# A change to a kernel

A Trainium2 kernel in raw Bass. Each change is traced through the code before it is run; then its result is given, and at the end why.

## The inputs

From the reference program:

~~~python
kernel_name = 'mk_macaron_d1_jaxref_r8_de7a00'
~~~

The reference program's inputs, by name, type and shape:

~~~text
L0_attn_x: float32 [8, 256, 128]
L0_attn_w_q: float32 [128, 128]
L0_attn_w_k: float32 [128, 128]
L0_attn_w_v: float32 [128, 128]
L0_attn_w_o: float32 [128, 128]
L0_ffn_Wg: float32 [128, 8]
L0_ffn_bg: float32 [8]
L0_ffn_W1: float32 [8, 128, 512]
L0_ffn_b1: float32 [8, 512]
L0_ffn_W2: float32 [8, 512, 128]
L0_ffn_b2: float32 [8, 128]
L0_ffn_gamma: float32 [128]
L0_ffn_beta: float32 [128]
~~~

## The kernel

This version passes the check below. Parts that the changes do not touch are left out, as marked.

~~~python
from contextlib import ExitStack
import concourse.bass as bass
import numpy as np
from concourse import mybir
F32 = mybir.dt.float32
F32R = mybir.dt.float32r
U32 = mybir.dt.uint32
ALU = mybir.AluOpType
ACT = mybir.ActivationFunctionType
AX = mybir.AxisListType
P = 128
BATCH, SEQ, D = 8, 256, 128
HEADS, HD = 16, 8
EXPERTS, HID = 8, 512
LN_EPS = 1e-5
TOKENS = BATCH * SEQ
TILES = TOKENS // P
GROUP = 512
GROUPS = TOKENS // GROUP
GT = GROUP // P
CH = HID // P
BT = SEQ // P
HG = 4
SLOT = P // HG
TU = 16
SU = 8
SCALE = HD ** -0.5
SMALL = 9
M0, M1 = 6, 7
class Steps:
    def __init__(self, base):
        self.base, self.n = base, 0
    def up(self):
        self.n += 1
        return 1
# ... lines 36 to 43 stand in the diff
            return ctx.enter_context(nc.sbuf_tensor(name, shape, dt))
        def sem(name):
            return ctx.enter_context(nc.semaphore(name))
        ps = ctx.enter_context(nc.psum_tensor("ps", [P, 8, 512], F32))
        gate_rows = nc.dram_tensor("gate_rows", [2 * GROUPS, EXPERTS, GROUP], F32, kind="Internal").ap()
        x_tok = sb("x_tok", [P, TILES, D])
# ... lines 50 to 53 left out
        ident = sb("ident", [P, P])
# ... lines 55 to 62 left out
        wa_hi = sb("wa_hi", [P, 6, P], F32R)
        wa_lo = sb("wa_lo", [P, 6, P], F32R)
        sel_r = sb("sel_r", [P, 4, HG, P], F32R)
# ... lines 66 to 100 left out
        prob = stage[:, :].rearrange("p (u n) -> p u n", u=TU)
        qk4 = ring_hi[:, :].rearrange("p (s g m n) -> p s g m n", s=2, g=HG, m=2)
        ax_hi = x_hi[:, 0:512].rearrange("p (s n) -> p s n", s=2)
        ax_lo = x_lo[:, 0:512].rearrange("p (s n) -> p s n", s=2)
        rot_hi = x_hi[:, 512:1536].rearrange("p (s m n) -> p s m n", s=2, m=2)
        rot_lo = x_lo[:, 512:1536].rearrange("p (s m n) -> p s m n", s=2, m=2)
        qs4 = ring_lo[:, 1024:2048].rearrange("p (g n) -> p g n", g=HG)
        shift = ring_lo[:, 2048:3072]
        shift_v = shift.rearrange("p (t h c) -> p t h c", t=BT, h=HEADS)
        yt_hi = ring_lo[:, 3072:3328]
        yt_lo = ring_lo[:, 3328:3584]
        t_cos = bcast[:, 0:512].rearrange("p (m n) -> p m n", m=2)
        t_sin = bcast[:, 512:1024].rearrange("p (m n) -> p m n", m=2)
        rot = bcast[:, 1024:1536].rearrange("p (m n) -> p m n", m=2)
        y4 = bcast[:, 1536:2560].rearrange("p (g n) -> p g n", g=HG)
        y_tok = bcast[:, 2560:2816].rearrange("p (t n) -> p t n", t=BT)
        v4 = ring_g[:, :].rearrange("p (s t h c) -> p s t h c", s=2, t=BT, h=HEADS)
# ... lines 118 to 130 left out
        gt_filled, gt_copied, gt_stored, base_filled = (
            sem("gt_filled"), sem("gt_copied"), sem("gt_stored"), sem("base_filled"))
# ... lines 133 to 139 left out
        qk_filled, cos_done, qks_filled, sin_done, rot_ready = (
            sem("qk_filled"), sem("cos_done"), sem("qks_filled"), sem("sin_done"), sem("rot_ready"))
        v_filled, v_ready, sel_filled, qk4_ready = sem("v_filled"), sem("v_ready"), sem("sel_filled"), sem("qk4_ready")
        s_filled, max_done, shift_ready = sem("s_filled"), sem("max_done"), sem("shift_ready")
        qs_filled, qs_ready = sem("qs_filled"), sem("qs_ready")
        t_filled, exp_done = sem("t_filled"), sem("exp_done")
        pv_filled, y4_ready, yq_filled, y_ready = sem("pv_filled"), sem("y4_ready"), sem("yq_filled"), sem("y_ready")
        yt_filled, ythi_done, yt_ready, o_filled, att_done = (
            sem("yt_filled"), sem("ythi_done"), sem("yt_ready"), sem("o_filled"), sem("att_done"))
        stored = sem("stored")
        block = ctx.enter_context(nc.Block())
        def tiles(g, n=GT):
            return bass.ds(g * n, n)
        @block.sync
        def _(sp):
# ... lines 155 to 162 left out
            def store_x(g):
                sp.wait_ge(x_done, GROUPS + g + 1)
                sp.dma_start(out[tiles(g), :, :].rearrange("t p d -> p t d"),
                             x_tok[:, tiles(g), :]).then_inc(stored, 16)
# ... lines 167 to 208 left out
        def _(gp):
# ... lines 210 to 226 left out
            def low_rotated(b, p):
                gp.wait_ge(rot_hi_done, b + 1)
                gp.tensor_tensor(rot_lo[:, p, :, :], rot, rot_hi[:, p, :, :].bitcast(F32),
                                 ALU.subtract).then_inc(rot_ready, 1)
# ... lines 231 to 296 left out
        def _(pe):
            def pass3(out_ap, wh, wl, vh, vl, start=True, stop=True):
                pe.matmul(out_ap, wh, vh, start=start, stop=False)
                pe.matmul(out_ap, wh, vl, start=False, stop=False)
                return pe.matmul(out_ap, wl, vh, start=False, stop=stop)
            def transpose_x(n, bank=M0):
                pe.wait_ge(ln_done, n + 1)
                for t in range(GT):
                    mm = pe.transpose(ps[:, bank, t * P:(t + 1) * P], xn[:, t, :], ident[:, :])
                mm.then_inc(xt_filled, 1)
            def router(n, bank=M1):
                pe.wait_ge(xt_copied, n + 1)
                for t in range(GT):
                    mm = pe.matmul(ps[:, bank, t * EXPERTS:(t + 1) * EXPERTS], x_t[:, t * P:(t + 1) * P],
                                   wg_sb[:, :], start=True, stop=True)
                mm.then_inc(logits_filled, 1)
            def transpose_gates(n, bank=M1):
                pe.wait_ge(gates_ready, n + 1)
                for t in range(GT):
                    mm = pe.transpose(ps[0:EXPERTS, bank, t * P:(t + 1) * P], gates[:, t, :], ident[:, :])
                mm.then_inc(gt_filled, 1)
            def base(n, g):
# ... lines 319 to 322 left out
                pe.matmul(ps[:, M0, :], ident_r[:, :], x_lo[:, cols], start=False, stop=True).then_inc(base_filled, 1)
# ... lines 324 to 336 left out
            def down(n, e):
# ... lines 338 to 340 left out
                for c in range(CH):
                    pe.wait_ge(lo_done, s * CH + c + 1)
                    w = slice(c * P, (c + 1) * P)
                    mm = pass3(ps[:, 4 + e % 2, :], w_hi[:, 1, e, w], w_lo[:, 1, e, w],
                               g_hi[:, e % 2, c, :], g_lo[:, e % 2, c, :], c == 0, c == CH - 1)
                mm.then_inc(down_filled, 1)
            def transpose_out(n, bank=M1):
                pe.wait_ge(acc_done, EXPERTS * (n + 1))
                for t in range(GT):
                    mm = pe.transpose(ps[:, bank, t * P:(t + 1) * P], acc[:, t * P:(t + 1) * P], ident[:, :])
                mm.then_inc(tail_filled, 1)
            def a_transpose_x(b):
                pe.wait_ge(a_ln_done, b + 1)
# ... lines 354 to 387 stand in the diff
                    down(n, e)
                    if e == 0 and not (isinstance(g, int) and g == 0):
# ... lines 390 to 392 left out
                    if e + 2 < EXPERTS:
                        up(n, g, e + 2, first)
# ... lines 395 to 407 left out
            def first_head():
                transpose_x(0)
                pe.wait_ge(small_loaded, 16 * SMALL)
                router(0)
# ... lines 412 to 415 left out
            def second_head():
                pe.wait_ge(gt_copied, GROUPS + 1)
# ... lines 418 to 618 stand in the diff
                    batch(2 * i + 2, 0)
# ... lines 620 to 631 stand in the diff
            body(0, 0, first=True)
            with pe.Fori(1, GROUPS - 1) as g:
# ... lines 634 to 642 left out
        def _(act):
            def copy_x(n, g, bank=M0):
                act.wait_ge(xt_filled, n + 1)
                act.activation(x_t[:, :], ps[:, bank, :], ACT.Copy)
                act.activation(x_hi[:, bass.ds(g * GROUP, GROUP)], ps[:, bank, :], ACT.Copy).then_inc(xt_copied, 1)
            def copy_gates(n, bank=M1):
                act.wait_ge(gt_filled, n + 1)
                if not (isinstance(n, int) and n == 0):
                    act.wait_ge(gt_stored, 16 * n)
                act.activation(gates_t[:, :], ps[0:EXPERTS, bank, :], ACT.Copy).then_inc(gt_copied, 1)
# ... lines 653 to 663 left out
            def a_copy_x(b, p):
                act.wait_ge(a_xt_filled, b + 1)
                act.activation(ax_hi[:, p, :], ps[:, M1, 0:SEQ], ACT.Copy).then_inc(a_xhi_done, 1)
            def body(phase, g, last=False):
                n = phase * GROUPS + g
                for e in range(EXPERTS):
# ... lines 670 to 673 left out
                    if not last:
                        if e == 3:
                            copy_x(n + 1, g + 1)
                        if e == 6:
# ... lines 678 to 750 stand in the diff
                    batch(2 * i + 2, 0)
                batch(5, 1)
# ... lines 753 to 759 stand in the diff
            copy_x(0, 0)
            gelu(0, 0)
            copy_gates(0)
            gelu(0, 1)
# ... lines 764 to 770 stand in the diff
            gelu(GROUPS, 1)
            body(1, 0)
# ... lines 773 to 776 left out
        def _(vec):
# ... lines 778 to 796 left out
            def norm_in(g, n, stats_part=True, apply_part=True):
                if stats_part:
                    norm_stats(lambda t: x_tile(g, t, GT), GT, pre_norm, n)
                if apply_part:
                    norm_apply(lambda t: xn[:, t, :], lambda t: x_tile(g, t, GT), GT, pre_norm, n)\
                        .then_inc(ln_done, 1)
            def low_x(n, g, bank=M0):
                vec.wait_ge(xt_copied, n + 1)
                cols = bass.ds(g * GROUP, GROUP)
                vec.tensor_tensor(x_lo[:, cols], ps[:, bank, :], x_hi[:, cols].bitcast(F32),
                                  ALU.subtract).then_inc(xlo_done, 1)
            def gating(n, first_part=True, second_part=True, bank=M1):
                iota_b = iota_sb[:, :].unsqueeze(1).broadcast_to([P, GT, EXPERTS])
                if first_part:
                    at = Steps(n * GATE_STEPS)
                    vec.wait_ge(logits_filled, n + 1)
                    vec.tensor_tensor(logits[:, :, :], ps[:, bank, 0:GT * EXPERTS].rearrange("p (t e) -> p t e", t=GT),
                                      bg_sb[:, :].unsqueeze(1).broadcast_to([P, GT, EXPERTS]),
                                      ALU.add).then_inc(gate_steps, at.up())
                    vec.wait_ge(gate_steps, at.now())
# ... lines 817 to 819 left out
                    op.then_inc(gate_steps, at.up())
                    vec.wait_ge(gate_steps, at.now())
                    vec.tensor_tensor(gap, top[:, :, 1], top[:, :, 0], ALU.subtract).then_inc(gap_ready, 1)
                    for t in range(GT):
                        op = vec.max_index(top_at[:, t, :], top[:, t, :], logits[:, t, :])
                    op.then_inc(gate_steps, at.up())
                    vec.wait_ge(gate_steps, at.now())
                    vec.tensor_copy(top_f[:, :, :], top_at[:, :, 0:2]).then_inc(gate_steps, at.up())
                    vec.wait_ge(gate_steps, at.now())
# ... lines 829 to 832 left out
                if second_part:
                    at = Steps(n * GATE_STEPS + 4)
                    vec.wait_ge(e2_ready, n + 1)
                    vec.tensor_scalar(share2[:, :], e2, 1.0, None, ALU.add).then_inc(gate_steps, at.up())
                    vec.wait_ge(gate_steps, at.now())
                    vec.reciprocal(share1, share2[:, :]).then_inc(gate_steps, at.up())
                    vec.wait_ge(gate_steps, at.now())
                    vec.tensor_tensor(share2[:, :], e2, share1, ALU.mult).then_inc(gate_steps, at.up())
                    vec.tensor_tensor(pick1[:, :, :], pick1[:, :, :],
                                      share1.unsqueeze(2).broadcast_to([P, GT, EXPERTS]), ALU.mult)
                    vec.wait_ge(gate_steps, at.now())
                    vec.tensor_tensor(gates[:, :, :], gates[:, :, :],
                                      share2[:, :].unsqueeze(2).broadcast_to([P, GT, EXPERTS]),
                                      ALU.mult).then_inc(gate_steps, at.up())
                    vec.wait_ge(gate_steps, at.now())
                    vec.tensor_tensor(gates[:, :, :], gates[:, :, :], pick1[:, :, :], ALU.add).then_inc(gates_ready, 1)
                    assert 4 + at.n == GATE_STEPS
            def scale_out(n, e):
# ... lines 851 to 857 left out
                if e == 0:
# ... lines 859 to 862 left out
                    vec.tensor_tensor(acc[:, :], ps[:, M0, :], tmp[:, 0, :], ALU.add).then_inc(acc_done, 1)
            def low_g(n, e):
                s = n * EXPERTS + e
                for c in range(CH):
                    vec.wait_ge(gelu_done, s * CH + c + 1)
                    vec.tensor_tensor(g_lo[:, e % 2, c, :], g_full[:, c, :], g_hi[:, e % 2, c, :].bitcast(F32),
                                      ALU.subtract).then_inc(lo_done, 1)
# ... lines 870 to 886 left out
            def a_norm(b, stats_part=True, apply_part=True):
                if stats_part:
                    norm_stats(lambda t: x_tile(b, t, BT), BT, att_norm, b)
                if apply_part:
                    norm_apply(lambda t: xn[:, t, :], lambda t: x_tile(b, t, BT), BT, att_norm, b)\
                        .then_inc(a_ln_done, 1)
            def a_low_x(b, p):
# ... lines 894 to 906 stand in the diff
                    vec.wait_ge(rot_ready, b)
                vec.tensor_tensor(rot, t_cos, t_sin, ALU.add).then_inc(rot_sum, 1)
                vec.wait_ge(rot_sum, b + 1)
# ... lines 910 to 920 stand in the diff
                    vec.wait_ge(att_loaded, 32)
                    vec.tensor_copy(sel_r[:, :, :, :].rearrange("p a g m -> p (a g m)"), sel_raw)\
# ... lines 923 to 926 left out
                if e == 2:
                    a_norm(0, stats_part=False)
                    wa_flat = wa_hi[:, :, :].rearrange("p a m -> p (a m)")
                    vec.tensor_copy(wa_flat, wa_raw).then_inc(att_split, 1)
                    vec.wait_ge(att_split, 2)
                    vec.tensor_tensor(wa_lo[:, :, :].rearrange("p a m -> p (a m)"), wa_raw,
                                      wa_flat.bitcast(F32), ALU.subtract).then_inc(att_split, 1)
                if e == 3:
                    a_norm(1, apply_part=False)
                if e == 4:
# ... lines 937 to 948 stand in the diff
                    scale_out(n, e)
                    if e == 5 and not last:
                        gating(n + 1, second_part=False)
# ... lines 952 to 955 left out
                    if first and e + 4 < EXPERTS:
                        split_high(e + 4)
                    behind = not (isinstance(g, int) and g == 0)
# ... lines 959 to 962 left out
                    if not last:
                        if e == 1:
                            if first:
                                for later in x_loaded[1:]:
                                    vec.wait_ge(later, 16)
                            norm_in(g + 1, n + 1, apply_part=False)
                        if e == 2:
                            norm_in(g + 1, n + 1, stats_part=False)
                        if e == 4:
                            low_x(n + 1, g + 1)
                        if e == 5:
                            gating(n + 1, first_part=False)
# ... lines 975 to 981 stand in the diff
                elif last:
                    finish(g, n)
            def first_head():
                norm_in(0, 0)
                split_high(0)
                low_x(0, 0)
# ... lines 988 to 990 left out
                gating(0)
                split_high(3)
# ... lines 993 to 999 stand in the diff
                vec.wait_ge(yq_filled, 2 * b + t + 1)
                heads = ps[:, M1 - t, :].rearrange("p (h c) -> p h c", h=HEADS)
                if t == 1 or not (isinstance(b, int) and b == 0):
                    vec.wait_ge(y_ready, 2 * b + t)
                vec.reciprocal(rden[:, :], heads[:, :, HD]).then_inc(rden_ready, 1)
                vec.wait_ge(rden_ready, 2 * b + t + 1)
# ... lines 1006 to 1060 stand in the diff
                maxima(0, 1)
                a_norm(2, apply_part=False)
                maxima(0, 2)
                a_norm(2, stats_part=False)
                maxima(0, 3)
                vec.wait_ge(shift_zeroed, 1)
                negate(0, 0)
                maxima(0, 4, 5, 6, 7)
                negate(0, 1)
                batch(0, 0, tail=False)
# ... lines 1071 to 1073 left out
                batch(5, 1, norm=False)
                batch(6, 0, project_next=False, norm=False)
# ... lines 1076 to 1088 stand in the diff
                body(0, g)
            body(0, GROUPS - 1, last=True)
# ... lines 1091 to 1097 left out
def shape_constants():
    pair = np.arange(HD // 2, dtype=np.float32)
# ... lines 1100 to 1107 left out
    parts = ((0, 2), (1,), (0, 1), (2,))
# ... lines 1109 to 1118 left out
def kernel(L0_attn_x, L0_attn_w_q, L0_attn_w_k, L0_attn_w_v, L0_attn_w_o, L0_ffn_Wg, L0_ffn_bg, L0_ffn_W1,
# ... lines 1120 to 1122 left out
    def rows(a):
# ... lines 1124 to 1149 left out
~~~

## The check

Each version is built for the chip and then run in the instruction-level simulator with its race detector on. The run must end, and the outputs must be finite and agree with the reference within bounds. A version can fail by a data race, a semaphore race, a deadlock, NaN or inf, wrong values, a read of memory that it has not written, or a refusal by the build. The simulator fills memory that was never written with NaN and refuses most reads of bytes that still belong to an earlier tile.

## Change 1, to the kernel above

~~~diff
--- before.py
+++ after.py
@@ -36,8 +36,12 @@
     def now(self):
         return self.base + self.n
 GATE_STEPS = 8
-CLOCK_UNITS = (0, 2, 4, 9, 10, 12)
-START_SCORES, START_SCORES_T = 1, 1
+STEPS = 8
+MAX_BUF, EXP_BUF = 1, 2
+EXP_BANK = 2 * MAX_BUF
+HEAD_X, HEAD_R = 0, 1
+KEEP_STEPS = ()
+START_SCORES = 1
 def build(nc, x, w1, w2, wg, bg, b1, b2, gamma, beta, watt, rope, sel, ones_at, eye, iota8, out):
     with ExitStack() as ctx:
         def sb(name, shape, dt=F32):
@@ -354,34 +358,34 @@
                 for t in range(BT):
                     mm = pe.transpose(ps[:, M1, t * P:(t + 1) * P], xn[:, t, :], ident[:, :])
                 mm.then_inc(a_xt_filled, 1)
-            def project(p, first_w):
+            def project(p, first_w, bank):
                 for m in range(2):
-                    mm = pass3(ps[:, M0, m * SEQ:(m + 1) * SEQ], wa_hi[:, first_w + m, :], wa_lo[:, first_w + m, :],
+                    mm = pass3(ps[:, bank, m * SEQ:(m + 1) * SEQ], wa_hi[:, first_w + m, :], wa_lo[:, first_w + m, :],
                                ax_hi[:, p, :], ax_lo[:, p, :])
                 return mm
-            def qk(b, p):
+            def qk(b, p, bank=M1):
                 pe.wait_ge(a_xlo_done, b + 1)
-                project(p, 0).then_inc(qk_filled, 1)
-            def qk_swapped(b, p):
+                project(p, 0, bank).then_inc(qk_filled, 1)
+            def qk_swapped(b, p, bank=M1):
                 pe.wait_ge(cos_done, b + 1)
-                project(p, 2).then_inc(qks_filled, 1)
-            def values(b, p):
+                project(p, 2, bank).then_inc(qks_filled, 1)
+            def values(b, p, bank=M1):
                 for t in range(BT):
                     rows = slice(t * P, (t + 1) * P)
-                    mm = pass3(ps[:, M0, rows], ax_hi[:, p, rows], ax_lo[:, p, rows], wa_hi[:, 4, :], wa_lo[:, 4, :])
+                    mm = pass3(ps[:, bank, rows], ax_hi[:, p, rows], ax_lo[:, p, rows], wa_hi[:, 4, :], wa_lo[:, 4, :])
                 mm.then_inc(v_filled, 1)
             def start_attention(e):
                 if e == 3:
                     a_transpose_x(0)
                 if e == 5:
                     pe.wait_ge(att_split, 3)
-                    qk(0, 0)
+                    qk(0, 0, M0)
                     a_transpose_x(1)
                 if e == 6:
-                    qk_swapped(0, 0)
+                    qk_swapped(0, 0, M0)
                 if e == 7:
                     pe.wait_ge(sin_done, 1)
-                    qk(1, 1)
+                    qk(1, 1, M0)
             def body(phase, g, first=False, last=False):
                 n = phase * GROUPS + g
                 for e in range(EXPERTS):
@@ -418,201 +422,184 @@
                 up(GROUPS, 0, 0)
                 base(GROUPS, 0)
                 up(GROUPS, 0, 1)
-            def place(b, p, g):
+            def place(b, p, g, bank):
                 if g == 0:
                     pe.wait_ge(rot_ready, b + 1)
                 for m in range(2):
-                    o = ps[:, M1 - g % 2, m * SEQ:(m + 1) * SEQ]
+                    o = ps[:, bank, m * SEQ:(m + 1) * SEQ]
                     pe.matmul(o, sel_r[:, 2 * m, g, :], rot_hi[:, p, m, :], start=True, stop=False)
                     mm = pe.matmul(o, sel_r[:, 2 * m + 1, g, :], rot_lo[:, p, m, :], start=False, stop=True)
                 mm.then_inc(sel_filled, 1)
             def keep_clock(bank, times):
                 for _ in range(times):
                     pe.matmul(ps[:, bank, :], ident_r[:, :], sel_r[:, 0, :, :], start=True, stop=True)
-            def scores(b, p, *us):
+            def scores_part(p, u, gg):
+                pair, t, jp = u // 4, u // 2 % 2, (u + 1) % 2
+                for jj in range(2):
+                    r = slice(SLOT * (2 * jp + jj), SLOT * (2 * jp + jj + 1))
+                    mm = pe.matmul(ps[:, 2 * (u % MAX_BUF) + jj, gg * SEQ:(gg + 1) * SEQ],
+                                   qk4[r, p, 2 * pair + gg, 0, t * P:(t + 1) * P],
+                                   qk4[r, p, 2 * pair + gg, 1, :], start=True, stop=True)
+                return mm
+            def scores_t_part(p, v, gg):
+                pair, t, jp = v // 4, v // 2 % 2, v % 2
+                g = 2 * pair + gg
+                for jj in range(2):
+                    r = slice(SLOT * (2 * jp + jj), SLOT * (2 * jp + jj + 1))
+                    mm = pe.matmul(ps[:, EXP_BANK + 2 * (v % EXP_BUF) + jj, gg * SEQ:(gg + 1) * SEQ],
+                                   qk4[r, p, g, 1, t * P:(t + 1) * P], qs4[r, g, :], start=True, stop=True)
+                return mm
+            def scores_free(b, u):
+                pe.wait_ge(max_done, SU * b + u + 1)
+                if u % 4 == 0:
+                    pe.wait_ge(qk4_ready, 4 * b + 2 * (u // 4) + 2)
+            def first_scores(*us):
                 for u in us:
-                    pair, t, jp = u // 4, u // 2 % 2, u % 2
-                    pe.wait_ge(max_done, SU * b + u + 1)
-                    if u % 4 == 0:
-                        pe.wait_ge(qk4_ready, 4 * b + 2 * pair + 2)
-                    if isinstance(b, int) and b == 0:
-                        keep_clock(2 * (u % 2), START_SCORES)
-                    for gg in range(2):
-                        for jj in range(2):
-                            r = slice(SLOT * (2 * jp + jj), SLOT * (2 * jp + jj + 1))
-                            mm = pe.matmul(ps[:, 2 * (u % 2) + jj, gg * SEQ:(gg + 1) * SEQ],
-                                           qk4[r, p, 2 * pair + gg, 0, t * P:(t + 1) * P],
-                                           qk4[r, p, 2 * pair + gg, 1, :], start=True, stop=True)
-                    mm.then_inc(s_filled, 1)
-            def place_shifted(b, p, pair):
+                    scores_free(0, u)
+                    keep_clock(2 * (u % MAX_BUF), START_SCORES)
+                    scores_part(0, u, 0)
+                    scores_part(0, u, 1).then_inc(s_filled, 1)
+            def step(b, p, v, scores_next):
+                q = 1 - p
+                if scores_next:
+                    scores_free(b + 1, v)
+                if v % 4 == 0:
+                    pe.wait_ge(qs_ready, 2 * b + v // 4 + 1)
+                pe.wait_ge(exp_done, STEPS * b + v + 1)
+                if v in KEEP_STEPS:
+                    keep_clock(EXP_BANK + 2 * (v % EXP_BUF), 1)
+                scores_t_part(p, v, 0)
+                if scores_next:
+                    scores_part(q, v, 0)
+                scores_t_part(p, v, 1).then_inc(t_filled, 1)
+                if scores_next:
+                    scores_part(q, v, 1).then_inc(s_filled, 1)
+            def place_shifted(b, p, pair, bank=M0):
                 pe.wait_ge(shift_ready, 2 * b + pair + 1)
                 for gg in range(2):
                     g = 2 * pair + gg
                     at = gg * SEQ
-                    pe.matmul(ps[:, M1 - pair, at:at + SEQ], sel_r[:, 0, g, :], rot_hi[:, p, 0, :],
+                    pe.matmul(ps[:, bank, at:at + SEQ], sel_r[:, 0, g, :], rot_hi[:, p, 0, :],
                               start=True, stop=False, skip_group_check=True)
-                    pe.matmul(ps[:, M1 - pair, at:at + SEQ], sel_r[:, 1, g, :], rot_lo[:, p, 0, :],
+                    pe.matmul(ps[:, bank, at:at + SEQ], sel_r[:, 1, g, :], rot_lo[:, p, 0, :],
                               start=False, stop=False, skip_group_check=True)
                     for t in range(BT):
-                        mm = pe.matmul(ps[:, M1 - pair, at + t * P:at + (t + 1) * P],
+                        mm = pe.matmul(ps[:, bank, at + t * P:at + (t + 1) * P],
                                        shift[:, t * 512 + g * P:t * 512 + (g + 1) * P], ident_r[:, :],
                                        start=False, stop=(t == BT - 1), skip_group_check=True)
                 mm.then_inc(qs_filled, 1)
-            def scores_t(b, p, *us):
-                for u in us:
-                    pair, t, j = u // 8, u // 4 % 2, u % 4
-                    pe.wait_ge(exp_done, TU * b + u + 1)
-                    if u % 8 == 0:
-                        pe.wait_ge(qs_ready, 2 * b + pair + 1)
-                    first = isinstance(b, int) and b == 0
-                    keep_clock(4 + u % 2, START_SCORES_T if first else int(u in CLOCK_UNITS))
-                    r = slice(SLOT * j, SLOT * (j + 1))
-                    for gg in range(2):
-                        g = 2 * pair + gg
-                        mm = pe.matmul(ps[:, 4 + u % 2, gg * SEQ:(gg + 1) * SEQ],
-                                       qk4[r, p, g, 1, t * P:(t + 1) * P], qs4[r, g, :], start=True, stop=True)
-                    mm.then_inc(t_filled, 1)
-            def weigh(b, p, pair, *parts):
-                if 0 in parts:
-                    pe.wait_ge(exp_done, TU * b + 8 * pair + 8 + 2)
-                for part in parts:
-                    gg, t = part // 2, part % 2
-                    for j in range(4):
-                        h = 4 * (2 * pair + gg) + j
-                        mm = pe.matmul(ps[SLOT * j:SLOT * (j + 1), M0 + pair, gg * SEQ:(gg + 1) * SEQ],
-                                       v4[:, p, t, h, :], prob[:, 8 * pair + 4 * t + j, gg * SEQ:(gg + 1) * SEQ],
-                                       start=(t == 0), stop=(t == BT - 1))
-                if 3 in parts:
-                    mm.then_inc(pv_filled, 1)
+            def weigh(b, p, pair):
+                pe.wait_ge(exp_done, STEPS * b + 4 * pair + 4 + EXP_BUF)
+                for gg in range(2):
+                    for t in range(BT):
+                        for j in range(4):
+                            h = 4 * (2 * pair + gg) + j
+                            mm = pe.matmul(ps[SLOT * j:SLOT * (j + 1), M0 + pair, gg * SEQ:(gg + 1) * SEQ],
+                                           v4[:, p, t, h, :], prob[:, 8 * pair + 4 * t + j, gg * SEQ:(gg + 1) * SEQ],
+                                           start=(t == 0), stop=(t == BT - 1))
+                mm.then_inc(pv_filled, 1)
             def turn_y(b, t):
                 pe.wait_ge(y4_ready, 2 * b + 2)
                 for g in range(HG):
                     mm = pe.transpose(ps[:, M1 - t, g * P:(g + 1) * P], y4[:, g, t * P:(t + 1) * P], ident[:, :])
                 mm.then_inc(yq_filled, 1)
-            def transpose_y(b):
+            def transpose_y(b, bank=M0):
                 pe.wait_ge(y_ready, 2 * b + 2)
                 for t in range(BT):
-                    mm = pe.transpose(ps[:, M1, t * P:(t + 1) * P], y_tok[:, t, :], ident[:, :])
+                    mm = pe.transpose(ps[:, bank, t * P:(t + 1) * P], y_tok[:, t, :], ident[:, :])
                 mm.then_inc(yt_filled, 1)
-            def project_out(b):
+            def project_out(b, bank=M0):
                 pe.wait_ge(yt_ready, b + 1)
                 for t in range(BT):
                     rows = slice(t * P, (t + 1) * P)
-                    mm = pass3(ps[:, M1, rows], yt_hi[:, rows], yt_lo[:, rows], wa_hi[:, 5, :], wa_lo[:, 5, :])
+                    mm = pass3(ps[:, bank, rows], yt_hi[:, rows], yt_lo[:, rows], wa_hi[:, 5, :], wa_lo[:, 5, :])
                 mm.then_inc(o_filled, 1)
             def batch(b, p, tail=True, place_next=True, project_next=True):
                 q, last = 1 - p, not place_next
-                if place_next:
-                    if tail:
-                        pe.wait_ge(att_done, b)
-                    pe.wait_ge(qs_ready, 2 * b + 1)
-                    place(b + 1, q, 0)
+                step(b, p, 0, place_next)
+                if last:
+                    pe.wait_ge(v_ready, BATCH)
                 if tail:
-                    pe.wait_ge(y4_ready, 2 * b - 1)
-                else:
-                    pe.wait_ge(v_ready, 1)
-                if place_next:
-                    place(b + 1, q, 1)
-                scores_t(b, p, 0, 1)
-                if place_next:
-                    scores(b + 1, q, 0)
-                    place(b + 1, q, 2)
-                place_shifted(b, p, 1)
-                scores_t(b, p, 2)
-                if place_next:
-                    scores(b + 1, q, 1)
-                    pe.wait_ge(qs_ready, 2 * b + 2)
-                    place(b + 1, q, 3)
-                scores_t(b, p, 3)
+                    weigh(b - 1, q, 1)
+                if place_next:
+                    place(b + 1, q, 2, M0)
+                step(b, p, 1, place_next)
+                if tail:
+                    turn_y(b - 1, 0)
                 if place_next:
                     pe.wait_ge(qk4_ready, 4 * b + 7)
                 else:
-                    pe.wait_ge(att_done, b)
+                    pe.wait_ge(y4_ready, 2 * b)
+                    transpose_x(GROUPS, HEAD_X)
+                place_shifted(b, p, 1)
+                step(b, p, 2, place_next)
+                if tail:
+                    pe.wait_ge(qs_ready, 2 * b + 2)
+                    turn_y(b - 1, 1)
+                if place_next:
+                    if tail:
+                        pe.wait_ge(y_ready, 2 * b - 1)
+                    place(b + 1, q, 3, M1)
+                step(b, p, 3, place_next)
+                if last:
+                    router(GROUPS, HEAD_R)
                 if project_next:
+                    pe.wait_ge(qk4_ready, 4 * b + 8)
                     a_transpose_x(b + 2)
-                scores_t(b, p, 4)
-                if place_next:
-                    scores(b + 1, q, 2)
-                    pe.wait_ge(qk4_ready, 4 * b + 8)
-                scores_t(b, p, 5)
+                if tail:
+                    transpose_y(b - 1)
+                step(b, p, 4, place_next)
+                if tail:
+                    project_out(b - 1)
                 if project_next:
                     qk(b + 2, p)
-                if tail:
-                    weigh(b - 1, q, 1, 0)
-                scores_t(b, p, 6)
-                if tail:
-                    weigh(b - 1, q, 1, 1)
-                if place_next:
-                    scores(b + 1, q, 3)
-                scores_t(b, p, 7)
+                step(b, p, 5, place_next)
                 if project_next:
                     qk_swapped(b + 2, p)
                 if tail:
-                    weigh(b - 1, q, 1, 2)
-                if place_next:
-                    scores(b + 1, q, 4)
-                if tail:
-                    weigh(b - 1, q, 1, 3)
-                scores_t(b, p, 8)
-                if tail:
-                    turn_y(b - 1, 0)
-                if last:
-                    transpose_x(GROUPS, 2)
-                scores_t(b, p, 9)
+                    pe.wait_ge(att_done, b + 1)
+                if place_next:
+                    place_shifted(b + 1, q, 0)
+                step(b, p, 6, place_next)
+                if place_next:
+                    pe.wait_ge(qs_ready, 2 * b + 3)
+                weigh(b, p, 0)
                 if project_next:
                     pe.wait_ge(sin_done, b + 3)
                 if place_next:
                     values(b + 1, q)
-                    scores(b + 1, q, 5)
-                scores_t(b, p, 10)
-                if place_next:
+                step(b, p, 7, place_next)
+                if project_next:
                     pe.wait_ge(v_ready, b + 2)
-                if tail:
-                    turn_y(b - 1, 1)
-                if place_next:
-                    scores(b + 1, q, 6)
-                    if tail:
-                        pe.wait_ge(y_ready, 2 * b - 1)
-                    place_shifted(b + 1, q, 0)
-                scores_t(b, p, 11)
-                if place_next:
-                    pe.wait_ge(qs_ready, 2 * b + 3)
-                if tail:
-                    transpose_y(b - 1)
+                    place(b + 2, p, 0, M1)
+                    pe.wait_ge(y4_ready, 2 * b + 1)
+                    place(b + 2, p, 1, M0)
                 if last:
-                    router(GROUPS, 3)
-                weigh(b, p, 0, 0)
-                if place_next:
-                    scores(b + 1, q, 7)
-                scores_t(b, p, 12)
-                weigh(b, p, 0, 1)
-                if tail:
-                    project_out(b - 1)
-                scores_t(b, p, 13)
-                weigh(b, p, 0, 2, 3)
-                scores_t(b, p, 14, 15)
-                if last:
-                    transpose_gates(GROUPS, 3)
+                    transpose_gates(GROUPS, HEAD_R)
             def attention():
-                place(0, 0, 0)
-                qk_swapped(1, 1)
+                place(0, 0, 0, M1)
+                qk_swapped(1, 1, M0)
                 pe.wait_ge(sin_done, 2)
-                place(0, 0, 1)
+                place(0, 0, 1, M0)
                 transpose_out(GROUPS - 1, 3)
                 pe.wait_ge(qk4_ready, 1)
-                place(0, 0, 2)
-                scores(0, 0, 0)
+                place(0, 0, 2, M1)
+                first_scores(0)
                 pe.wait_ge(qk4_ready, 2)
-                place(0, 0, 3)
+                place(0, 0, 3, M0)
                 pe.wait_ge(post_ready, GROUPS)
-                scores(0, 0, 1)
+                first_scores(1)
                 pe.wait_ge(ones_set, 1)
                 pe.wait_ge(qk4_ready, 4)
-                values(0, 0)
-                scores(0, 0, 2, 3, 4)
+                values(0, 0, M0)
+                first_scores(2, 3, 4)
                 pe.wait_ge(shift_zeroed, 1)
-                place_shifted(0, 0, 0)
-                scores(0, 0, 5, 6, 7)
+                place_shifted(0, 0, 0, M1)
+                first_scores(5, 6, 7)
+                pe.wait_ge(qs_ready, 1)
+                place(1, 1, 0, M1)
+                pe.wait_ge(v_ready, 1)
+                place(1, 1, 1, M0)
                 batch(0, 0, tail=False)
                 with pe.Fori(0, 2) as i:
                     batch(2 * i + 1, 1)
@@ -620,12 +607,12 @@
                 batch(5, 1)
                 batch(6, 0, project_next=False)
                 batch(7, 1, place_next=False, project_next=False)
-                pe.wait_ge(att_done, BATCH)
-                weigh(BATCH - 1, 1, 1, 0, 1, 2, 3)
+                pe.wait_ge(y4_ready, 2 * BATCH - 1)
+                weigh(BATCH - 1, 1, 1)
                 turn_y(BATCH - 1, 0)
                 turn_y(BATCH - 1, 1)
-                transpose_y(BATCH - 1)
-                project_out(BATCH - 1)
+                transpose_y(BATCH - 1, M1)
+                project_out(BATCH - 1, M1)
             pe.wait_ge(eye_loaded, 16)
             pe.wait_ge(eye_split, 1)
             first_head()
@@ -678,73 +665,74 @@
                             copy_gates(n + 1)
                     elif phase == 0 and e in (3, 5):
                         a_copy_x(e // 2 - 1, e // 2 - 1)
-            def copy_values(b, p):
+            def copy_values(b, p, bank=M1):
                 act.wait_ge(v_filled, b + 1)
                 act.activation(v4[:, p, :, :, 0:HD],
-                               ps[:, M0, 0:SEQ].rearrange("p (t h c) -> p t h c", t=BT, h=HEADS),
+                               ps[:, bank, 0:SEQ].rearrange("p (t h c) -> p t h c", t=BT, h=HEADS),
                                ACT.Copy).then_inc(v_ready, 1)
-            def copy_placed(b, p, g):
+            def copy_placed(b, p, g, bank):
                 act.wait_ge(sel_filled, 4 * b + g + 1)
-                act.activation(qk4[:, p, g, :, :], ps[:, M1 - g % 2, :].rearrange("p (m n) -> p m n", m=2),
+                act.activation(qk4[:, p, g, :, :], ps[:, bank, :].rearrange("p (m n) -> p m n", m=2),
                                ACT.Identity, bias=shift_row[:, :]).then_inc(qk4_ready, 1)
-            def copy_shifted(b, pair):
+            def copy_shifted(b, pair, bank=M0):
                 act.wait_ge(qs_filled, 2 * b + pair + 1)
                 act.activation(qs4[:, 2 * pair:2 * pair + 2, :],
-                               ps[:, M1 - pair, :].rearrange("p (g n) -> p g n", g=2), ACT.Copy).then_inc(qs_ready, 1)
-            def exps(b, *us):
-                for u in us:
-                    act.wait_ge(t_filled, TU * b + u + 1)
-                    act.activation(prob[:, u, :], ps[:, 4 + u % 2, :], ACT.Exp, scale=SCALE).then_inc(exp_done, 1)
+                               ps[:, bank, :].rearrange("p (g n) -> p g n", g=2), ACT.Copy).then_inc(qs_ready, 1)
+            def exps(b, v):
+                at = EXP_BANK + 2 * (v % EXP_BUF)
+                act.wait_ge(t_filled, STEPS * b + v + 1)
+                act.activation(prob[:, 2 * v:2 * v + 2, :], ps[:, at:at + 2, :], ACT.Exp, scale=SCALE)\
+                    .then_inc(exp_done, 1)
             def copy_weighed(b, pair):
                 act.wait_ge(pv_filled, 2 * b + pair + 1)
                 act.activation(y4[:, 2 * pair:2 * pair + 2, :],
                                ps[:, M0 + pair, :].rearrange("p (g n) -> p g n", g=2), ACT.Copy).then_inc(y4_ready, 1)
-            def copy_y(b):
+            def copy_y(b, bank=M0):
                 act.wait_ge(yt_filled, b + 1)
-                act.activation(yt_hi, ps[:, M1, 0:SEQ], ACT.Copy).then_inc(ythi_done, 1)
+                act.activation(yt_hi, ps[:, bank, 0:SEQ], ACT.Copy).then_inc(ythi_done, 1)
             def batch(b, p, tail=True, place_next=True, project_next=True):
                 q, last = 1 - p, not place_next
-                if place_next:
-                    copy_placed(b + 1, q, 0)
-                    copy_placed(b + 1, q, 1)
-                exps(b, 0, 1)
-                if place_next:
-                    copy_placed(b + 1, q, 2)
+                exps(b, 0)
+                if tail:
+                    copy_weighed(b - 1, 1)
+                if place_next:
+                    copy_placed(b + 1, q, 2, M0)
+                exps(b, 1)
+                if last:
+                    copy_x(GROUPS, 0, HEAD_X)
                 copy_shifted(b, 1)
                 exps(b, 2)
                 if place_next:
-                    copy_placed(b + 1, q, 3)
+                    copy_placed(b + 1, q, 3, M1)
                 exps(b, 3)
                 if project_next:
                     a_copy_x(b + 2, p)
-                exps(b, 4, 5, 6, 7)
-                if tail:
-                    copy_weighed(b - 1, 1)
-                exps(b, 8)
-                if last:
-                    copy_x(GROUPS, 0, 2)
-                exps(b, 9)
-                if place_next:
-                    copy_values(b + 1, q)
-                exps(b, 10)
-                if place_next:
-                    copy_shifted(b + 1, 0)
-                exps(b, 11)
                 if tail:
                     copy_y(b - 1)
-                exps(b, 12, 13)
+                exps(b, 4)
+                exps(b, 5)
+                if place_next:
+                    copy_shifted(b + 1, 0)
+                exps(b, 6)
                 copy_weighed(b, 0)
-                exps(b, 14, 15)
+                if place_next:
+                    copy_values(b + 1, q)
+                exps(b, 7)
+                if project_next:
+                    copy_placed(b + 2, p, 0, M1)
+                    copy_placed(b + 2, p, 1, M0)
                 if last:
-                    copy_gates(GROUPS, 3)
+                    copy_gates(GROUPS, HEAD_R)
             def attention():
-                copy_placed(0, 0, 0)
-                copy_placed(0, 0, 1)
-                copy_placed(0, 0, 2)
-                copy_placed(0, 0, 3)
+                copy_placed(0, 0, 0, M1)
+                copy_placed(0, 0, 1, M0)
+                copy_placed(0, 0, 2, M1)
+                copy_placed(0, 0, 3, M0)
                 act.wait_ge(ones_set, 1)
-                copy_values(0, 0)
-                copy_shifted(0, 0)
+                copy_values(0, 0, M0)
+                copy_shifted(0, 0, M1)
+                copy_placed(1, 1, 0, M1)
+                copy_placed(1, 1, 1, M0)
                 batch(0, 0, tail=False)
                 with act.Fori(0, 2) as i:
                     batch(2 * i + 1, 1)
@@ -753,7 +741,7 @@
                 batch(6, 0, project_next=False)
                 batch(7, 1, place_next=False, project_next=False)
                 copy_weighed(BATCH - 1, 1)
-                copy_y(BATCH - 1)
+                copy_y(BATCH - 1, M1)
             act.wait_ge(consts_set, 3)
             act.activation(rden[:, 0:GT], neg_half, ACT.Gelu)
             act.wait_ge(small_loaded, 16 * SMALL)
@@ -764,7 +752,7 @@
             with act.Fori(0, GROUPS - 1) as g:
                 body(0, g)
             body(0, GROUPS - 1, last=True)
-            act.sem_inc(exp_done, 2)
+            act.sem_inc(exp_done, EXP_BUF)
             act.wait_ge(att_split, 3)
             attention()
             gelu(GROUPS, 0)
@@ -894,13 +882,13 @@
                 vec.wait_ge(a_xhi_done, b + 1)
                 vec.tensor_tensor(ax_lo[:, p, :], ps[:, M1, 0:SEQ], ax_hi[:, p, :].bitcast(F32),
                                   ALU.subtract).then_inc(a_xlo_done, 1)
-            def rotate_cos(b):
+            def rotate_cos(b, bank=M1):
                 vec.wait_ge(qk_filled, b + 1)
-                vec.tensor_tensor(t_cos, ps[:, M0, :].rearrange("p (m n) -> p m n", m=2),
+                vec.tensor_tensor(t_cos, ps[:, bank, :].rearrange("p (m n) -> p m n", m=2),
                                   rope_sb[:, 0:1, :].broadcast_to([P, 2, SEQ]), ALU.mult).then_inc(cos_done, 1)
-            def rotate_sin(b, p):
+            def rotate_sin(b, p, bank=M1):
                 vec.wait_ge(qks_filled, b + 1)
-                vec.tensor_tensor(t_sin, ps[:, M0, :].rearrange("p (m n) -> p m n", m=2),
+                vec.tensor_tensor(t_sin, ps[:, bank, :].rearrange("p (m n) -> p m n", m=2),
                                   rope_sb[:, 1:2, :].broadcast_to([P, 2, SEQ]), ALU.mult).then_inc(sin_done, 1)
                 vec.wait_ge(sin_done, b + 1)
                 if not (isinstance(b, int) and b == 0):
@@ -910,11 +898,12 @@
                 vec.tensor_copy(rot_hi[:, p, :, :], rot).then_inc(rot_hi_done, 1)
             def maxima(b, *us):
                 for u in us:
-                    pair, t, jp = u // 4, u // 2 % 2, u % 2
+                    pair, t, jp = u // 4, u // 2 % 2, (u + 1) % 2
+                    at = 2 * (u % MAX_BUF)
                     vec.wait_ge(s_filled, SU * b + u + 1)
                     vec.tensor_reduce(
                         mx[:, t, :].rearrange("p (r g j) -> p r j g", r=2, g=2)[:, pair, 2 * jp:2 * jp + 2, :],
-                        ps[:, 2 * (u % 2):2 * (u % 2) + 2, :].rearrange("p j (g n) -> p j g n", g=2),
+                        ps[:, at:at + 2, :].rearrange("p j (g n) -> p j g n", g=2),
                         AX.X, ALU.max).then_inc(max_done, 1)
             def start_attention(e):
                 if e == 0:
@@ -937,12 +926,12 @@
                     a_low_x(0, 0)
                     a_norm(1, stats_part=False)
                 if e == 5:
-                    rotate_cos(0)
+                    rotate_cos(0, M0)
                 if e == 6:
-                    rotate_sin(0, 0)
+                    rotate_sin(0, 0, M0)
                     a_low_x(1, 1)
                 if e == 7:
-                    rotate_cos(1)
+                    rotate_cos(1, M0)
             def body(phase, g, first=False, last=False):
                 n = phase * GROUPS + g
                 for e in range(EXPERTS):
@@ -975,7 +964,7 @@
                     elif phase == 0:
                         start_attention(e)
                 if last and phase == 0:
-                    rotate_sin(1, 1)
+                    rotate_sin(1, 1, M0)
                     finish(g, n, apply_part=False, bank=3)
                     maxima(0, 0)
                     finish(g, n, stats_part=False, bank=3)
@@ -993,7 +982,7 @@
                 low_g(0, 0)
                 low_g(0, 1)
             def negate(b, pair):
-                vec.wait_ge(max_done, SU * b + 4 * pair + 4 + 2)
+                vec.wait_ge(max_done, SU * b + 4 * pair + 4 + MAX_BUF)
                 vec.tensor_scalar(shift_v[:, :, 8 * pair:8 * pair + 8, 24:25].rearrange("p t h c -> p t (h c)"),
                                   mx[:, :, 8 * pair:8 * pair + 8], -1.0, None, ALU.mult).then_inc(shift_ready, 1)
             def divide(b, t):
@@ -1006,55 +995,57 @@
                 vec.tensor_tensor(y_tok[:, t, :].rearrange("p (h c) -> p h c", h=HEADS), heads[:, :, 0:HD],
                                   rden[:, :].unsqueeze(2).broadcast_to([P, HEADS, HD]),
                                   ALU.mult).then_inc(y_ready, 1)
-            def low_y(b):
+            def low_y(b, bank=M0):
                 vec.wait_ge(ythi_done, b + 1)
-                vec.tensor_tensor(yt_lo, ps[:, M1, 0:SEQ], yt_hi.bitcast(F32), ALU.subtract).then_inc(yt_ready, 1)
-            def add_attention(b):
+                vec.tensor_tensor(yt_lo, ps[:, bank, 0:SEQ], yt_hi.bitcast(F32), ALU.subtract).then_inc(yt_ready, 1)
+            def add_attention(b, bank=M0):
                 vec.wait_ge(o_filled, b + 1)
-                vec.tensor_tensor(x_tok[:, tiles(b, BT), :], ps[:, M1, 0:SEQ].rearrange("p (t d) -> p t d", t=BT),
+                vec.tensor_tensor(x_tok[:, tiles(b, BT), :], ps[:, bank, 0:SEQ].rearrange("p (t d) -> p t d", t=BT),
                                   x_tok[:, tiles(b, BT), :], ALU.add).then_inc(att_done, 1)
             def batch(b, p, tail=True, place_next=True, project_next=True, norm=True):
                 last = not place_next
                 if place_next:
-                    maxima(b + 1, 0, 1)
-                if project_next:
-                    a_low_x(b + 2, p)
+                    maxima(b + 1, 0)
+                if last:
+                    norm_in(0, GROUPS)
+                if place_next:
+                    maxima(b + 1, 1)
+                if tail:
+                    divide(b - 1, 0)
                 if place_next:
                     maxima(b + 1, 2)
-                if project_next:
-                    rotate_cos(b + 2)
+                if last:
+                    low_x(GROUPS, 0, HEAD_X)
+                if tail:
+                    divide(b - 1, 1)
                 if place_next:
                     maxima(b + 1, 3)
                     negate(b + 1, 0)
                 if project_next:
+                    a_low_x(b + 2, p)
+                if tail:
+                    low_y(b - 1)
+                if place_next:
+                    maxima(b + 1, 4)
+                if tail:
+                    add_attention(b - 1)
+                if project_next:
+                    rotate_cos(b + 2)
+                if last:
+                    gating(GROUPS, second_part=False, bank=HEAD_R)
+                if place_next:
+                    maxima(b + 1, 5)
+                if project_next:
                     rotate_sin(b + 2, p)
                 if place_next:
-                    maxima(b + 1, 4)
+                    maxima(b + 1, 6)
                 if norm:
                     a_norm(b + 3, apply_part=False)
-                if last:
-                    norm_in(0, GROUPS)
-                if tail:
-                    divide(b - 1, 0)
-                if place_next:
-                    maxima(b + 1, 5)
-                if last:
-                    low_x(GROUPS, 0, 2)
-                if tail:
-                    divide(b - 1, 1)
-                if last:
-                    gating(GROUPS, second_part=False, bank=3)
-                if place_next:
-                    maxima(b + 1, 6)
+                if place_next:
+                    maxima(b + 1, 7)
+                    negate(b + 1, 1)
                 if norm:
                     a_norm(b + 3, stats_part=False)
-                if tail:
-                    low_y(b - 1)
-                if place_next:
-                    maxima(b + 1, 7)
-                    negate(b + 1, 1)
-                if tail:
-                    add_attention(b - 1)
                 if last:
                     gating(GROUPS, first_part=False)
             def attention():
@@ -1076,13 +1067,13 @@
                 batch(7, 1, place_next=False, project_next=False, norm=False)
                 divide(BATCH - 1, 0)
                 divide(BATCH - 1, 1)
-                low_y(BATCH - 1)
-                add_attention(BATCH - 1)
+                low_y(BATCH - 1, M1)
+                add_attention(BATCH - 1, M1)
             vec.wait_ge(eye_loaded, 16)
             vec.tensor_copy(ident_r[:, :], ident[:, :]).then_inc(eye_split, 1)
             vec.wait_ge(x_loaded[0], 16)
             first_head()
-            vec.sem_inc(max_done, 2)
+            vec.sem_inc(max_done, MAX_BUF)
             vec.sem_inc(att_done, 1)
             body(0, 0, first=True)
             with vec.Fori(1, GROUPS - 1) as g:
~~~

### Trace

1. Hunks, in order.
 - Constants: `MAX_BUF, EXP_BUF = 1, 2` gives `EXP_BANK` = 2. Scores use banks 0-1 and transposed scores use 2-5; M0 = 6, M1 = 7.
 - PE helpers: a `bank` argument is added, with projections now defaulting to M1.
 - PE `scores`/`scores_t` become `first_scores` and `step`. `weigh` is whole, and `batch` and the prologue are reordered.
 - ACT: `exps` covers two banks, and the copies take banks; `exp_done` is seeded with `EXP_BUF`.
 - Vector: `maxima` uses banks 0-1 with `jp = (u + 1) % 2`, `batch` is reordered, and `max_done` is seeded with 1.

2. Are the indices consistent? In `step`, v = 4·pair + 2t + jp. `prob[:, 2 * v:2 * v + 2, :]` therefore covers 8·pair + 4t + 2jp + jj, which is the unit `weigh` reads as `8 * pair + 4 * t + j`. `maxima` uses the same swapped jp as `scores_part`, so u=0 fills heads j=2,3 and stores `2*jp:2*jp+2` = 2:4. The values match.

3. Could two row tiles meet in one bank? The Trainium skill's PSUM page says that different row tiles may not write one bank at once. At even v, `scores_t_part` uses rows 0,1 into two of banks 2-5, and `scores_part` uses rows 2,3 into banks 0,1. At odd v they swap. Within one step each bank has one row tile. The next score unit changes row tile in banks 0-1 but first meets `pe.wait_ge(max_done, SU * b + u + 1)`. With seed 1 that means the previous unit has been reduced: u=0 needs 1, u=1 needs 2, and batch 1 unit 0 needs 9 = 1+8.

4. Banks 2-5: `exp_done >= 8b+v+1` with seed 2 means exponential v-2 has finished, the last user of those banks. At b=0, v=0 the seed suffices. Bank 3 then still held `transpose_out(GROUPS - 1, 3)`, but `post_ready >= GROUPS` stands before `first_scores(1)`, after `finish` in the vector order; its body is left out.

5. Prologue banks. M1 takes place(0,0), then place(0,2) after qk4_ready 1, then the shifted pair. Before that last write `qk4_ready >= 4` has passed. Then place(1,0) follows qs_ready 1. M0 takes the swapped projection, place(0,1) after sin_done 2, place(0,3) after qk4_ready 2, values after 4, and place(1,1) after v_ready 1. ACT copies are issued in that same order. Vector does `maxima(0, 0)` inside the finish split, and `negate(0, 0)` after maxima 3, before PE needs shift_ready 1. No wait faces backwards.

6. Middle batch, b=3, M1. On entry it holds place(4,0); step 0 waits qk4_ready 18, which covers copies (4,0) and (4,1).
 - `weigh(2,q,1)` writes M1, copied at y4_ready 6, which `turn_y(2,0)` waits for.
 - place(4,3) waits y_ready 5, the divide of half 0.
 - `a_transpose_x(5)` waits qk4_ready 20.
 - qk waits a_xlo_done 6, swapped waits cos_done 6, values waits sin_done 6, and the next place waits v_ready 5.
 Every reader is waited for.

7. The same batch, M0. place(4,2) follows the copy of (4,1). `place_shifted(3,·,1)` waits qk4_ready 19; `turn_y(2,1)` waits qs_ready 8; `transpose_y(2)` waits y_ready 6; `project_out` waits yt_ready 3. `place_shifted(4,·,0)` waits att_done 4, where seed 1 plus batches 0..2 makes 4. `weigh(3,·,0)` waits qs_ready 9, and place(5,1) waits y4_ready 7. All closed.

8. Batch 0 has no tail, so the qs_ready 2 wait before `turn_y` is absent. Does M0 lose protection before `place_shifted(1,1,0)`? Step 4 itself waits `qs_ready, 2 * b + v // 4 + 1` = 2, which closes it.

9. Batch 6 has no projection, so its explicit qk4_ready 32 is gone before `values(7)` writes M1. Step 4's `scores_free(7, 4)` waits 28+4 = 32. The v_ready wait also goes, but batch 7 has `pe.wait_ge(v_ready, BATCH)` before weigh(6,1) reuses M1.

10. SBUF reuse. exps(b,0) overwrites prob pair 0 only after step(b,0), issued after weigh(b-1,0). exps(b,4) follows step 4, after weigh(b-1,1). The TensorE page says matmuls complete in program order, so the completion increments cover those reads. qk4 slot p, groups 0,1, is rewritten after step 7; its readers were steps 0-3. qs4 pair 0 is rewritten after step 5, and pair 1 after step 1 of the next batch. `shift` pair 0 is rewritten after maxima 3, while `place_shifted(b,·,0)` ran in the previous batch.

11. Batch 7 head work. `transpose_x(GROUPS, HEAD_X)` writes bank 0. Its last reader, maxima(7,7), was waited for by `negate(7,1)` through max_done before `norm_in` raises ln_done. copy_x overwrites `ax_hi` after values(7), which precedes xt_filled. `low_x` waits xt_copied; the router uses bank 1; transpose_gates waits gates_ready, after gating's read. Batch 7 issues no scores into 0-1.

12. Cycle check in batch 7. Vector `norm_in` precedes divide(6,0), and PE turn_y(6,0) is before transpose_x. ACT copy_x follows exps 1, whose step came earlier. low_x then frees divide(6,1), feeding transpose_y and copy_y in the issued order. In a middle batch, low_y follows a_low_x, whose a_copy_x precedes copy_y on ACT, so project_out is reached. The gpsimd body is partly left out, but the relative order of rotations, norms and gating is unchanged.

13. Epilogue. y4_ready 15 frees M0, and M1 was divided (y_ready 14 waited). transpose_y(7) on M1 waits y_ready 16; copy_y, low_y and add_attention all name M1. base then reuses M0 after y_ready 16.

14. Legality: one ACT read over two banks is 1024 elements, below the skill's 4K PSUM limit. It also matches the output shape [P, 2, 512].

15. No fault stands. The riskiest new access is the single-buffered score pair in banks 0-1, closed by the `max_done` wait in `scores_free`. Left-out gpsimd, norm and `up` code keeps some doubt. The expected result is a pass.

Verdict before the run: it passes the check (chance of passing: 83 in 100).

### Result

The version passed the check. It also gave the right result on a Trainium2 chip.

## Why change 1 passed

A near version failed with a data race:

~~~text
PsumBankConflict: PSUM bank conflict (core 0): DVE READ(ps) and the earlier PE WRITE(ps) both use PSUM bank 6, partitions 0-31, and nothing orders them: the earlier instruction is PE instruction #2191 and engine DVE is only synchronized with PE instructions through #2176.
Prior Instruction I-3146 :  PE Matmult out=[dt.float32@ps_set+3072:[[4096, 128], [1, 512]]] in=[dt.float32r@x_lo_set:[[2048, 128], [1, 512]], dt.float32r@ident_r_set:[[128, 128], [1, 128]]] start_tensor_calc=False stop_tensor_calc=True tile_size=(128, 128) tile_position=(0, 0)  update:S[base_filled]++1
[cut]
~~~

From that version to this one:

~~~diff
--- before.py
+++ after.py
@@ -504,14 +504,14 @@
                     mm = pe.transpose(ps[:, M1 - t, g * P:(g + 1) * P], y4[:, g, t * P:(t + 1) * P], ident[:, :])
                 mm.then_inc(yq_filled, 1)
-            def transpose_y(b):
+            def transpose_y(b, bank=M0):
                 pe.wait_ge(y_ready, 2 * b + 2)
                 for t in range(BT):
-                    mm = pe.transpose(ps[:, M0, t * P:(t + 1) * P], y_tok[:, t, :], ident[:, :])
+                    mm = pe.transpose(ps[:, bank, t * P:(t + 1) * P], y_tok[:, t, :], ident[:, :])
                 mm.then_inc(yt_filled, 1)
-            def project_out(b):
+            def project_out(b, bank=M0):
                 pe.wait_ge(yt_ready, b + 1)
                 for t in range(BT):
                     rows = slice(t * P, (t + 1) * P)
-                    mm = pass3(ps[:, M0, rows], yt_hi[:, rows], yt_lo[:, rows], wa_hi[:, 5, :], wa_lo[:, 5, :])
+                    mm = pass3(ps[:, bank, rows], yt_hi[:, rows], yt_lo[:, rows], wa_hi[:, 5, :], wa_lo[:, 5, :])
                 mm.then_inc(o_filled, 1)
             def batch(b, p, tail=True, place_next=True, project_next=True):
@@ -612,6 +612,6 @@
                 turn_y(BATCH - 1, 0)
                 turn_y(BATCH - 1, 1)
-                transpose_y(BATCH - 1)
-                project_out(BATCH - 1)
+                transpose_y(BATCH - 1, M1)
+                project_out(BATCH - 1, M1)
             pe.wait_ge(eye_loaded, 16)
             pe.wait_ge(eye_split, 1)
@@ -688,7 +688,7 @@
                 act.activation(y4[:, 2 * pair:2 * pair + 2, :],
                                ps[:, M0 + pair, :].rearrange("p (g n) -> p g n", g=2), ACT.Copy).then_inc(y4_ready, 1)
-            def copy_y(b):
+            def copy_y(b, bank=M0):
                 act.wait_ge(yt_filled, b + 1)
-                act.activation(yt_hi, ps[:, M0, 0:SEQ], ACT.Copy).then_inc(ythi_done, 1)
+                act.activation(yt_hi, ps[:, bank, 0:SEQ], ACT.Copy).then_inc(ythi_done, 1)
             def batch(b, p, tail=True, place_next=True, project_next=True):
                 q, last = 1 - p, not place_next
@@ -742,5 +742,5 @@
                 batch(7, 1, place_next=False, project_next=False)
                 copy_weighed(BATCH - 1, 1)
-                copy_y(BATCH - 1)
+                copy_y(BATCH - 1, M1)
             act.wait_ge(consts_set, 3)
             act.activation(rden[:, 0:GT], neg_half, ACT.Gelu)
@@ -996,10 +996,10 @@
                                   rden[:, :].unsqueeze(2).broadcast_to([P, HEADS, HD]),
                                   ALU.mult).then_inc(y_ready, 1)
-            def low_y(b):
+            def low_y(b, bank=M0):
                 vec.wait_ge(ythi_done, b + 1)
-                vec.tensor_tensor(yt_lo, ps[:, M0, 0:SEQ], yt_hi.bitcast(F32), ALU.subtract).then_inc(yt_ready, 1)
-            def add_attention(b):
+                vec.tensor_tensor(yt_lo, ps[:, bank, 0:SEQ], yt_hi.bitcast(F32), ALU.subtract).then_inc(yt_ready, 1)
+            def add_attention(b, bank=M0):
                 vec.wait_ge(o_filled, b + 1)
-                vec.tensor_tensor(x_tok[:, tiles(b, BT), :], ps[:, M0, 0:SEQ].rearrange("p (t d) -> p t d", t=BT),
+                vec.tensor_tensor(x_tok[:, tiles(b, BT), :], ps[:, bank, 0:SEQ].rearrange("p (t d) -> p t d", t=BT),
                                   x_tok[:, tiles(b, BT), :], ALU.add).then_inc(att_done, 1)
             def batch(b, p, tail=True, place_next=True, project_next=True, norm=True):
@@ -1068,6 +1068,6 @@
                 divide(BATCH - 1, 0)
                 divide(BATCH - 1, 1)
-                low_y(BATCH - 1)
-                add_attention(BATCH - 1)
+                low_y(BATCH - 1, M1)
+                add_attention(BATCH - 1, M1)
             vec.wait_ge(eye_loaded, 16)
             vec.tensor_copy(ident_r[:, :], ident[:, :]).then_inc(eye_split, 1)
~~~

The easiest place to break is the end of attention, where `base(GROUPS, 0)` writes bank 6 (`ps[:, M0, :]`). In the near version `transpose_y(7)` and `project_out(7)` also used M0. `project_out` ends with `o_filled`, and no printed PE wait after it covers the vector read in `add_attention(7)`. The message names the write (`ps_set+3072` = 6·512, `x_lo_set`, `base_filled`) and a DVE read of bank 6 synchronized only through PE #2176. The message does not print that read. It is `add_attention(7)` by elimination: the lines that differ move only two vector reads, and `low_y(7)` is already covered by the `yt_ready` wait in `project_out`.

Here `transpose_y(BATCH - 1, M1)`, `project_out(BATCH - 1, M1)`, `copy_y`, `low_y` and `add_attention` all use bank 7. The last M0 reader is then `divide(7, 1)`, of the bank `turn_y(7, 1)` filled. PE waits for it in `pe.wait_ge(y_ready, 2 * b + 2)`, 16, inside `transpose_y`, before `base`. The kernel before the change also used M1 here.

The deciding rule, from the message and the Trainium skill's PSUM page, is that two engines' accesses to one bank × quadrant need an order, reads included. The body of `second_head` is printed, its first lines in the kernel and the rest as context in the diff, but its call, `up` and the first lines of `base` are left out; the message places `base` earlier than the read. This version also gave the right result on a chip; the near version on a chip is not run.

The trace in hindsight. The forecast was right. Step 13 decided it: "copy_y, low_y and add_attention all name M1" and "base then reuses M0 after y_ready 16" are the exact protection that the near version lacked. Recounted: `y_ready` 2·7+2 = 16, `y4_ready` 2·8−1 = 15, `qk4_ready` 28+2+2 = 32, `att_done` 1+3 = 4 at batch 3. Step 13 assumes the call order of `second_head`, which is left out; step 4 rests on the left-out body of `finish`, and step 12 on left-out gpsimd lines. The pass settles these for the simulator, and the chip result agrees.

To carry over. When PSUM banks are reassigned in a phase's last batch, list the first writes of the next phase to each bank, and find the wait that covers the last reader on another engine; a drain that loop trips waited for may have no wait at the exit.
